# A change to a kernel

A Trainium2 kernel in raw Bass. Each change is traced through the code before it is run; then its result is given, and at the end why.

## The inputs

From the reference program:

~~~python
kernel_name = 'mk_rec_standalone_d1_rec_r8_14d24b'
~~~

The reference program's inputs, by name, type and shape:

~~~text
r_history_ids: int32 [512, 200]
r_history_mask: bool [512, 200]
r_target_ids: int32 [512]
L0_rec_emb: float32 [12500, 64]
L0_rec_W1a: float32 [256, 128]
L0_rec_b1a: float32 [128]
L0_rec_W2a: float32 [128, 1]
L0_rec_b2a: float32 [1]
L0_rec_W1p: float32 [256, 128]
L0_rec_b1p: float32 [128]
L0_rec_W2p: float32 [128, 1]
L0_rec_b2p: float32 [1]
~~~

## The kernel

This version passes the check below. Lines that stand in the diff are not repeated here, as marked.

~~~python
from contextlib import ExitStack
import concourse.bass as bass
from concourse import mybir
F32 = mybir.dt.float32
I32 = mybir.dt.int32
U32 = mybir.dt.uint32
ALU = mybir.AluOpType
ACT = mybir.ActivationFunctionType
AX = mybir.AxisListType
P = 128
CHUNK = 8
HALF = 4
RING = 4
BLOCK = RING * CHUNK
NEG_MASK = -3e38
NEG_START = -1e37
def din_attention(nc, ids, mask, target, emb, w1a, b1a, w2a, b2a, w1p, b1p, w2p, b2p, out):
    B, T = ids.shape
    V, D = emb.shape
    H = w1a.shape[1]
    G = B // P
    N = -(-T // BLOCK)
    K = G * N
    assert B == G * P and 2 * D == P and H == P and T % 2 == 0 and RING % 2 == 0
    with ExitStack() as ctx:
        def sb(name, shape, dt=F32):
            return ctx.enter_context(nc.sbuf_tensor(name, shape, dt))
        def psum(name, shape):
            return ctx.enter_context(nc.psum_tensor(name, shape, F32))
        def sem(name):
            return ctx.enter_context(nc.semaphore(name))
        raw_ids = sb("raw_ids", [P, G, T], I32)
        keys = sb("keys", [P, G, T])
        raw_target = sb("raw_target", [P, G], I32)
        wrap_target = sb("wrap_target", [P, G])
        target_idx = sb("target_idx", [P, G], U32)
        mask_u8 = sb("mask_u8", [P, G, T], mybir.dt.uint8)
        left = sb("left", [P, 2, T])
        top = sb("top", [P, 2, CHUNK])
# ... lines 40 to 50 stand in the diff
        saved_sum = sb("saved_sum", [P, G, D])
        saved_count = sb("saved_count", [P, G])
        saved_neg_max = sb("saved_neg_max", [P, G])
        ident = sb("ident", [P, P])
        w_feat = sb("w_feat", [P, H])
        w_diff = sb("w_diff", [D, H])
        w_target = sb("w_target", [D, H])
# ... lines 58 to 72 stand in the diff
        prob = sb("prob", [P, RING, CHUNK + 1])
        count = sb("count", [P, RING, CHUNK + 1])
# ... lines 75 to 91 stand in the diff
        top_ready, last_ready, removed = sem("top_ready"), sem("last_ready"), sem("removed")
        counted, lists_step, keys_kept = sem("counted"), sem("lists_step"), sem("keys_kept")
        left_max, left_sum, more_left_ready = sem("left_max"), sem("left_sum"), sem("more_left_ready")
        prob_counted, state_saved = sem("prob_counted"), sem("state_saved")
        target_in = sem("target_in")
        ids_in, mask_in = [sem("ids_in0"), sem("ids_in1")], [sem("mask_in0"), sem("mask_in1")]
        weights_in, out_stored = sem("weights_in"), sem("out_stored")
        zeroed, ident_ready = sem("zeroed"), sem("ident_ready")
# ... lines 100 to 113 stand in the diff
        pred_product, pred_relu_ready, logit_product = sem("pred_product"), sem("pred_relu_ready"), sem("logit_product")
        logits_ready = sem("logits_ready")
        WEIGHT_LOADS = 14
        block = ctx.enter_context(nc.Block())
        def needed(engine, level):
            return engine.value_load(more_left[0:1, bass.ds(level, 1)], min_val=0, max_val=1) != 0
        def further_levels(engine, compute):
            engine.wait_ge(more_left_ready, 1)
            with engine.If(needed(engine, 1)):
                with engine.Fori(1, N) as i:
                    with engine.If(needed(engine, i)):
                        compute(i)
                        engine.wait_ge(more_left_ready, i + 1)
                        engine.sem_inc(waited)
        @block.sync
        def _(sp):
            sp.dma_start(raw_target[:, :], target).then_inc(target_in, 16)
            for n, (lo, hi) in enumerate(((0, 1), (1, G))):
                rows = slice(lo * P, hi * P)
                sp.dma_start(raw_ids[:, lo:hi, :], ids[rows, :].rearrange("(g p) t -> p g t", p=P)
                             ).then_inc(ids_in[n], 16)
                sp.dma_start(mask_u8[:, lo:hi, :], mask[rows, :].rearrange("(g p) t -> p g t", p=P)
                             ).then_inc(mask_in[n], 16)
            for w1, feat_w, diff_w, target_w in ((w1a, w_feat, w_diff, w_target),
                                                 (w1p, wp_feat, wp_diff, wp_target)):
                sp.dma_start(feat_w[0:D, :], w1[0:D, :]).then_inc(weights_in, 16)
# ... lines 140 to 154 stand in the diff
        def _(pool):
            nc.gpsimd.memset(ones[:, :], 1.0).then_inc(ident_ready, 1)
            nc.gpsimd.memset(ident[:, :], 0.0).then_inc(zeroed, 1)
            pool.wait_ge(zeroed, 1)
            nc.gpsimd.affine_select(out=ident[:, :], in_=ident[:, :], compare_op=ALU.not_equal, fill=1.0,
                                    base=0, pattern=[[-1, P]], channel_multiplier=1).then_inc(ident_ready, 1)
            pool.wait_ge(target_idx_ready, 1)
            for g in range(G):
                pool.indirect_dma_start(t_rows[:, g, :], None, emb,
                                        bass.IndirectOffsetOnAxis(target_idx[:, g:g + 1], 0)
                                        ).then_inc(targets_gathered, 16)
            def gathers(k):
                for s in range(RING):
                    pool.wait_ge(idx_staged, k * RING + (s + 1))
                    pool.sem_inc(waited)
                    for j in range(CHUNK):
# ... lines 171 to 177 stand in the diff
            level(0)
            further_levels(pool, level)
        @block.tensor
        def _(pe):
            pe.wait_ge(ident_ready, 2)
            pe.wait_ge(targets_gathered, 16 * G)
            for g in range(G):
                last = nc.tensor.transpose(ps_misc[0:D, g * P:(g + 1) * P], t_rows[:, g, :], ident[:, :])
# ... lines 186 to 240 stand in the diff
        def _(act):
            def list_entries(k, s):
                r, half = k * RING + s, s % 2
                act.wait_ge(top_ready, r + 1)
                nc.scalar.copy(list_key[:, bass.ds(k * BLOCK + s * CHUNK, CHUNK)], top[:, half, :]
                               ).then_inc(counted, 1)
# ... lines 247 to 285 stand in the diff
        def _(dve):
            dve.wait_ge(target_in, 16)
            nc.vector.tensor_scalar(wrap_target[:, :], raw_target[:, :], 0, V, ALU.is_lt, ALU.mult
                                    ).then_inc(target_clamp, 1)
            dve.wait_ge(target_clamp, 1)
            nc.vector.tensor_tensor(wrap_target[:, :], wrap_target[:, :], raw_target[:, :], ALU.add
                                    ).then_inc(target_clamp, 1)
            dve.wait_ge(target_clamp, 2)
            nc.vector.tensor_scalar(target_idx[:, :], wrap_target[:, :], 0, V - 1, ALU.max, ALU.min
                                    ).then_inc(target_idx_ready, 1)
            flat_keys = keys[:, :, :].rearrange("p g t -> p (g t)")
            flat_ids = raw_ids[:, :, :].rearrange("p g t -> p (g t)")
            flat_mask = mask_u8[:, :, :].rearrange("p g t -> p (g t)")
            def make_keys(lo, hi, before):
                part = slice(lo * T, hi * T)
                nc.vector.tensor_scalar(flat_keys[:, part], flat_ids[:, part], 0, -V, ALU.is_lt, ALU.mult
                                        ).then_inc(keys_step, 1)
                dve.wait_ge(keys_step, before + 1)
                nc.vector.scalar_tensor_tensor(out=flat_keys[:, part], in0=flat_ids[:, part], scalar=-1.0,
                                               in1=flat_keys[:, part], op0=ALU.mult, op1=ALU.add
                                               ).then_inc(keys_step, 1)
                dve.wait_ge(keys_step, before + 2)
                nc.vector.tensor_scalar(flat_keys[:, part], flat_keys[:, part], 0, -(V - 1), ALU.min, ALU.max
                                        ).then_inc(keys_step, 1)
                dve.wait_ge(keys_step, before + 3)
                nc.vector.scalar_tensor_tensor(out=flat_keys[:, part], in0=flat_keys[:, part], scalar=float(V),
                                               in1=flat_mask[:, part], op0=ALU.add, op1=ALU.mult
                                               ).then_inc(keys_step, 1)
                dve.wait_ge(keys_step, before + 4)
            def list_round(k, s):
                r, half, other = k * RING + s, s % 2, (s + 1) % 2
                nc.vector.max(top[:, half, :], left[:, half, :]).then_inc(top_ready, 1)
                dve.wait_ge(top_ready, r + 1)
                last = top[:, half, CHUNK - 1:CHUNK]
                nc.vector.tensor_scalar(half_less_last[:, half:half + 1], last, -1.0, 0.5, ALU.mult, ALU.add
                                        ).then_inc(last_ready, 1)
                if not (isinstance(k, int) and r == 0):
                    dve.wait_ge(counted, r * 2)
                nc.vector.scalar_tensor_tensor(out=left[:, other, :], in0=left[:, half, :], scalar=last,
                                               in1=left[:, half, :], op0=ALU.is_lt, op1=ALU.mult
                                               ).then_inc(removed, 1)
                dve.wait_ge(removed, r + 1)
                dve.sem_inc(waited)
            def stage(s):
                nc.vector.scalar_tensor_tensor(out=idx[:, s * CHUNK:(s + 1) * CHUNK], in0=top[:, s % 2, :],
                                               scalar=1.0, in1=table_size[:, :], op0=ALU.max, op1=ALU.subtract,
                                               reverse1=True).then_inc(idx_staged, 1)
            def finish_lists(k):
                dve.wait_ge(counted, (k + 1) * (2 * RING))
                keys_of = list_key[:, bass.ds(k * BLOCK, BLOCK)]
                nc.vector.tensor_scalar(multiplicity[:, bass.ds(k * BLOCK, BLOCK)], keys_of, 0.0, None, ALU.is_gt
                                        ).then_inc(lists_step, 1)
                nc.vector.tensor_scalar(neg_bias[:, bass.ds(k * BLOCK, BLOCK)], keys_of, 0.0, -NEG_MASK,
                                        ALU.is_equal, ALU.mult).then_inc(lists_step, 1)
                nc.vector.tensor_scalar(copies[:, :], sign_sum[:, bass.ds(k * RING, RING)], 0.5,
                                        T / 2 - (CHUNK - 1), ALU.mult, ALU.add).then_inc(lists_step, 1)
                dve.wait_ge(lists_step, k * 4 + 3)
                lasts = multiplicity[:, bass.ds(k * BLOCK, BLOCK)].rearrange(
                    "p (c j) -> p c j", j=CHUNK)[:, :, CHUNK - 1]
# ... lines 345 to 372 stand in the diff
            nc.vector.memset(count[:, :, :], 1.0).then_inc(constants_ready, 1)
            nc.vector.memset(saved_sum[:, :, :], 0.0).then_inc(constants_ready, 1)
            nc.vector.memset(saved_count[:, :], 0.0).then_inc(constants_ready, 1)
# ... lines 376 to 466 stand in the diff
                                      hist[:, 0, CHUNK, 0, :]).then_inc(state_saved, 1)
                nc.vector.tensor_copy(saved_count[:, bass.ds(g, 1)], count[:, 0, CHUNK:CHUNK + 1]
# ... lines 469 to 493 stand in the diff
    from concourse import mybir as mb
    from concourse.bass_utils import run_bass_kernel_spmd
    nc = bacc.Bacc("TRN2", target_bir_lowering=False, num_devices=1)
    order = ["r_history_ids", "r_history_mask", "r_target_ids", "L0_rec_emb", "L0_rec_W1a", "L0_rec_b1a",
             "L0_rec_W2a", "L0_rec_b2a", "L0_rec_W1p", "L0_rec_b1p", "L0_rec_W2p", "L0_rec_b2p"]
    arrays, args = {}, []
    for name in order:
        a = np.ascontiguousarray(inputs[name])
        if name == "r_target_ids":
            a = np.ascontiguousarray(a.reshape(-1, P).T)
        arrays[name] = a
        args.append(nc.dram_tensor(name, a.shape, mb.dt.from_np(a.dtype), kind="ExternalInput").ap())
    out = nc.dram_tensor("logits_out", (inputs["r_target_ids"].shape[0],), mb.dt.float32,
                         kind="ExternalOutput").ap()
    din_attention(nc, *args, out)
    r = run_bass_kernel_spmd(nc, [arrays], core_ids=[0])
    return r.results[0]["logits_out"]
~~~

## The check

Each version is built for the chip and then run in the instruction-level simulator with its race detector on. The run must end, and the outputs must be finite and agree with the reference within bounds. A version can fail by a data race, a semaphore race, a deadlock, NaN or inf, wrong values, a read of memory that it has not written, or a refusal by the build. The simulator fills memory that was never written with NaN and refuses most reads of bytes that still belong to an earlier tile.

## Change 1, to the kernel above

~~~diff
--- before.py
+++ after.py
@@ -40,11 +40,11 @@
         half_less_last = sb("half_less_last", [P, 2])
         signs = sb("signs", [P, 2, T])
         table_size = sb("table_size", [P, CHUNK])
-        list_key = sb("list_key", [P, (K + 1) * BLOCK])
-        sign_sum = sb("sign_sum", [P, (K + 1) * RING])
+        list_key = sb("list_key", [P, K * BLOCK])
+        sign_sum = sb("sign_sum", [P, K * RING])
         copies = sb("copies", [P, RING])
-        multiplicity = sb("multiplicity", [P, (K + 1) * BLOCK])
-        neg_bias = sb("neg_bias", [P, (K + 1) * BLOCK])
+        multiplicity = sb("multiplicity", [P, K * BLOCK])
+        neg_bias = sb("neg_bias", [P, K * BLOCK])
         most_left = sb("most_left", [P, 1])
         ones = sb("ones", [P, 1])
         more_left = sb("more_left", [1, N + 1], I32)
@@ -58,15 +58,17 @@
         wp_feat = sb("wp_feat", [P, H])
         wp_diff = sb("wp_diff", [D, H])
         wp_target = sb("wp_target", [D, H])
-        w2a_row = sb("w2a_row", [P, H])
+        w2a_sb = sb("w2a_sb", [H, 1])
+        neg_w2a = sb("neg_w2a", [H, 1])
         w2p_sb = sb("w2p_sb", [H, 1])
-        b1a_row = sb("b1a_row", [P, H])
+        b1a_sb = sb("b1a_sb", [H, 1])
         b1p_sb = sb("b1p_sb", [H, 1])
         b2a_sb = sb("b2a_sb", [P, 1])
         b2p_sb = sb("b2p_sb", [1, 1])
         t_rows = sb("t_rows", [P, G, D])
         t_cols = sb("t_cols", [D, G, P])
-        c_row = sb("c_row", [P, G, H])
+        neg_c = sb("neg_c", [H, G, P])
+        row_bias = sb("row_bias", [P, G])
         idx = sb("idx", [P, BLOCK], U32)
         hist = sb("hist", [P, RING, CHUNK + 1, 2, D])
         neg_score = sb("neg_score", [P, RING, CHUNK + 1])
@@ -75,17 +77,17 @@
         prob_sum = sb("prob_sum", [P, CHUNK + 1])
         weighted = sb("weighted", [P, CHUNK + 1, D])
         feat = sb("feat", [P, 2, HALF, P])
-        hidden = sb("hidden", [P, 2, HALF, H])
-        relu_w2 = sb("relu_w2", [P, CHUNK, H])
-        neg_dot = sb("neg_dot", [P, RING, CHUNK])
+        hidden = sb("hidden", [H, 2, HALF, P])
+        group_bias = sb("group_bias", [P, 1])
         denom = sb("denom", [P, 1])
         inv = sb("inv", [P, 1])
-        user = sb("user", [P, 2, D])
-        user_feat = sb("user_feat", [P, P])
-        user_relu = sb("user_relu", [H, P])
+        user = sb("user", [P, G, 2, D])
+        user_feat = sb("user_feat", [P, G, P])
+        user_relu = sb("user_relu", [H, G, P])
         logits = sb("logits", [1, B])
         ps_h = psum("ps_h", [P, 2, HALF, P])
-        ps_hidden = psum("ps_hidden", [P, 2, HALF, H])
+        ps_hidden = psum("ps_hidden", [H, 2, HALF, P])
+        ps_score = psum("ps_score", [P, 2, 512])
         ps_misc = psum("ps_misc", [P, 512])
         ps_pred = psum("ps_pred", [P, 512])
         keys_step, keys_copied = sem("keys_step"), sem("keys_copied")
@@ -100,14 +102,15 @@
         target_clamp = sem("target_clamp")
         target_idx_ready, targets_gathered = sem("target_idx_ready"), sem("targets_gathered")
         weights_folded, targets_transposed = sem("weights_folded"), sem("targets_transposed")
-        t_cols_ready, c_row_product = sem("t_cols_ready"), sem("c_row_product")
-        c_row_ready, constants_ready, state_loaded = sem("c_row_ready"), sem("constants_ready"), sem("state_loaded")
+        t_cols_ready, c_product, neg_c_ready = sem("t_cols_ready"), sem("c_product"), sem("neg_c_ready")
+        row_product, row_bias_ready = sem("row_product"), sem("row_bias_ready")
+        constants_ready, state_loaded = sem("constants_ready"), sem("state_loaded")
         waited = sem("waited")
         idx_staged = sem("idx_staged")
-        gathered = [sem(f"gathered{s}") for s in range(RING)]
+        gathered = [sem(f"gathered{q}") for q in range(2 * RING)]
         product_ready = sem("product_ready")
         h_transposed, feat_ready, hidden_product = sem("h_transposed"), sem("feat_ready"), sem("hidden_product")
-        hidden_ready, dots_ready, w2a_negated = sem("hidden_ready"), sem("dots_ready"), sem("w2a_negated")
+        hidden_ready, scores_product, w2a_negated = sem("hidden_ready"), sem("scores_product"), sem("w2a_negated")
         neg_score_ready, max_ready, probs_ready = sem("neg_score_ready"), sem("max_ready"), sem("probs_ready")
         weighted_ready, sums_ready, denom_ready = sem("weighted_ready"), sem("sums_ready"), sem("denom_ready")
         user_ready, user_transposed, user_feat_ready = sem("user_ready"), sem("user_transposed"), sem("user_feat_ready")
@@ -140,15 +143,14 @@
                 sp.dma_start(target_w[:, :], w1[D:2 * D, :]).then_inc(weights_in, 16)
                 sp.dma_start(diff_w[:, :], w1[2 * D:3 * D, :]).then_inc(weights_in, 16)
                 sp.dma_start(feat_w[D:2 * D, :], w1[3 * D:4 * D, :]).then_inc(weights_in, 16)
-            sp.dma_start(w2a_row[:, :], w2a.rearrange("h a -> a h").broadcast_to([P, H])).then_inc(weights_in, 16)
+            sp.dma_start(w2a_sb[:, :], w2a).then_inc(weights_in, 16)
             sp.dma_start(w2p_sb[:, :], w2p).then_inc(weights_in, 16)
-            sp.dma_start(b1a_row[:, :], b1a.rearrange("(a h) -> a h", a=1).broadcast_to([P, H])
-                         ).then_inc(weights_in, 16)
+            sp.dma_start(b1a_sb[:, :], b1a.rearrange("(h a) -> h a", a=1)).then_inc(weights_in, 16)
             sp.dma_start(b1p_sb[:, :], b1p.rearrange("(h a) -> h a", a=1)).then_inc(weights_in, 16)
             sp.dma_start(b2a_sb[:, :], b2a.rearrange("(h a) -> h a", a=1).broadcast_to([P, 1])).then_inc(weights_in, 16)
             sp.dma_start(b2p_sb[:, :], b2p.rearrange("(h a) -> h a", a=1)).then_inc(weights_in, 16)
-            sp.wait_ge(logits_ready, G)
-            further_levels(sp, lambda i: sp.wait_ge(logits_ready, (i + 1) * G))
+            sp.wait_ge(logits_ready, 2)
+            further_levels(sp, lambda i: sp.wait_ge(logits_ready, (i + 1) * 2))
             sp.dma_start(out.rearrange("(a b) -> a b", a=1), logits[:, :]).then_inc(out_stored, 16)
             sp.wait_ge(out_stored, 16)
         @block.gpsimd
@@ -171,7 +173,7 @@
                         col = s * CHUNK + j
                         pool.indirect_dma_start(hist[:, s, j, 0, :], None, emb,
                                                 bass.IndirectOffsetOnAxis(idx[:, col:col + 1], 0)
-                                                ).then_inc(gathered[s], 16)
+                                                ).then_inc(gathered[2 * s + j // HALF], 16)
             def level(i):
                 with pool.Fori(0, G) as g:
                     gathers(i * G + g)
@@ -186,55 +188,66 @@
             last.then_inc(targets_transposed, 1)
             pe.wait_ge(weights_folded, 4)
             pe.wait_ge(t_cols_ready, 1)
+            nc.tensor.matmul(ps_pred[:, :], w_target[:, :], t_cols[:, :, :].rearrange("d g p -> d (g p)"),
+                             start=True, stop=True).then_inc(c_product, 1)
+            pe.wait_ge(neg_c_ready, 1)
             for g in range(G):
-                last = nc.tensor.matmul(ps_pred[:, g * H:(g + 1) * H], t_cols[:, g, :], w_target[:, :],
-                                        start=True, stop=True)
-            last.then_inc(c_row_product, 1)
-            pe.wait_ge(t_cols_ready, 1)
-            pe.wait_ge(c_row_ready, 1)
-            def chunks_of(k, g):
+                last = nc.tensor.matmul(ps_misc[:, g:g + 1], neg_c[:, g, :], w2a_sb[:, :], start=True, stop=True)
+            last.then_inc(row_product, 1)
+            pe.wait_ge(row_bias_ready, 1)
+            pe.wait_ge(w2a_negated, 1)
+            def chunk(k, s):
                 first = k * (2 * RING)
-                for s in range(RING):
-                    pe.wait_ge(gathered[s], (k + 1) * (16 * CHUNK))
-                    pe.wait_ge(product_ready, k * RING + (s + 1))
-                    for half in range(2):
-                        q = 2 * s + half
-                        if q >= 2:
-                            pe.wait_ge(feat_ready, first + (q - 1))
-                        for j in range(HALF):
-                            last = nc.tensor.transpose(
-                                ps_h[:, half, j, :],
-                                hist[:, s, half * HALF + j, :, :].rearrange("p a d -> p (a d)"), ident[:, :])
-                        last.then_inc(h_transposed, 1)
-                    for half in range(2):
-                        q = 2 * s + half
-                        pe.wait_ge(feat_ready, first + (q + 1))
-                        if q >= 2:
-                            pe.wait_ge(hidden_ready, first + (q - 1))
-                        for j in range(HALF):
-                            last = nc.tensor.matmul(ps_hidden[:, half, j, :], feat[:, half, j, :], w_feat[:, :],
-                                                    start=True, stop=True)
-                        last.then_inc(hidden_product, 1)
-                pe.wait_ge(user_ready, (k + 1) * 2)
-                nc.tensor.transpose(ps_misc[:, 0:P], user[:, :, :].rearrange("p a d -> p (a d)"), ident[:, :]
-                                    ).then_inc(user_transposed, 1)
-                nc.tensor.matmul(ps_pred[:, 0:P], wp_target[:, :],
-                                 t_cols[:, bass.ds(g, 1), :].rearrange("d a p -> d (a p)"), start=True, stop=False)
-                pe.wait_ge(user_feat_ready, k + 1)
-                nc.tensor.matmul(ps_pred[:, 0:P], wp_feat[:, :], user_feat[:, :],
+                for half in range(2):
+                    q = 2 * s + half
+                    pe.wait_ge(product_ready, first + (q + 1))
+                    for j in range(HALF):
+                        last = nc.tensor.transpose(
+                            ps_h[:, half, j, :],
+                            hist[:, s, half * HALF + j, :, :].rearrange("p a d -> p (a d)"), ident[:, :])
+                    last.then_inc(h_transposed, 1)
+                    pe.wait_ge(feat_ready, first + (q + 1))
+                    nc.tensor.matmul(ps_hidden[:, half, :, :].rearrange("h j p -> h (j p)"), w_feat[:, :],
+                                     feat[:, half, :, :].rearrange("f j p -> f (j p)"),
+                                     start=True, stop=True).then_inc(hidden_product, 1)
+                    pe.wait_ge(hidden_ready, first + (q + 1))
+                    for j in range(HALF):
+                        slot = half * HALF + j
+                        last = nc.tensor.matmul(ps_score[:, s % 2, slot:slot + 1], hidden[:, half, j, :],
+                                                neg_w2a[:, :], start=True, stop=True)
+                    last.then_inc(scores_product, 1)
+            def predict(i, lo, hi, before):
+                cols = slice(lo * P, hi * P)
+                pe.wait_ge(user_ready, i * (2 * G) + 2 * hi)
+                for g in range(lo, hi):
+                    last = nc.tensor.transpose(ps_misc[:, g * P:(g + 1) * P],
+                                               user[:, g, :, :].rearrange("p a d -> p (a d)"), ident[:, :])
+                last.then_inc(user_transposed, 1)
+                nc.tensor.matmul(ps_pred[:, cols], wp_target[:, :],
+                                 t_cols[:, lo:hi, :].rearrange("d g p -> d (g p)"), start=True, stop=False)
+                pe.wait_ge(user_feat_ready, before + 1)
+                nc.tensor.matmul(ps_pred[:, cols], wp_feat[:, :],
+                                 user_feat[:, lo:hi, :].rearrange("f g p -> f (g p)"),
                                  start=False, stop=True).then_inc(pred_product, 1)
-                pe.wait_ge(pred_relu_ready, k + 1)
-                nc.tensor.matmul(ps_misc[0:1, P:2 * P], w2p_sb[:, :], user_relu[:, :],
+                pe.wait_ge(pred_relu_ready, before + 1)
+                nc.tensor.matmul(ps_misc[0:1, cols], w2p_sb[:, :],
+                                 user_relu[:, lo:hi, :].rearrange("h g p -> h (g p)"),
                                  start=True, stop=True).then_inc(logit_product, 1)
             def level(i):
                 with pe.Fori(0, G - 1) as g:
-                    chunks_of(i * G + g, g)
+                    for s in range(RING):
+                        chunk(i * G + g, s)
+                k = i * G + (G - 1)
+                chunk(k, 0)
                 pe.wait_ge(left_max, i + 1)
-                pe.wait_ge(logits_ready, i * G + (G - 1))
                 nc.tensor.matmul(ps_misc[0:1, 0:1], most_left[:, :], ones[:, :], start=True, stop=True
                                  ).then_inc(left_sum, 1)
+                chunk(k, 1)
                 pe.wait_ge(more_left_ready, i + 1)
-                chunks_of(i * G + (G - 1), G - 1)
+                predict(i, 0, G - 1, i * 2)
+                chunk(k, 2)
+                chunk(k, 3)
+                predict(i, G - 1, G, i * 2 + 1)
             level(0)
             further_levels(pe, level)
         @block.scalar
@@ -247,39 +260,40 @@
                 act.wait_ge(last_ready, r + 1)
                 nc.scalar.activation(signs[:, half, :], left[:, half, :], ACT.Sign, bias=half_less_last[:, half:half + 1],
                                      accum_out=sign_sum[:, bass.ds(k * RING + s, 1)]).then_inc(counted, 1)
-            def chunks_of(k, g):
-                first = k * (2 * RING)
-                def probs(s):
-                    act.wait_ge(max_ready, k * RING + (s + 1))
-                    nc.scalar.activation(prob[:, s, :], neg_score[:, s, :], ACT.Exp, scale=-1.0,
-                                         bias=neg_score[:, (s + 1) % RING, CHUNK:CHUNK + 1]
-                                         ).then_inc(probs_ready, 1)
-                def features(q):
-                    act.wait_ge(h_transposed, first + (q + 1))
-                    if q >= 2:
-                        act.wait_ge(hidden_product, first + (q - 1))
-                    nc.scalar.copy(feat[:, q % 2, :, :], ps_h[:, q % 2, :, :]).then_inc(feat_ready, 1)
-                features(0)
-                for s in range(RING):
-                    features(2 * s + 1)
-                    if s + 1 < RING:
-                        list_entries(k + 1, s)
-                        features(2 * s + 2)
-                    probs(s)
-                act.wait_ge(user_transposed, k + 1)
-                nc.scalar.copy(user_feat[:, :], ps_misc[:, 0:P]).then_inc(user_feat_ready, 1)
-                list_entries(k + 1, RING - 1)
-                act.wait_ge(pred_product, k + 1)
-                nc.scalar.activation(user_relu[:, :], ps_pred[:, 0:P], ACT.Relu,
-                                     bias=b1p_sb[:, 0:1]).then_inc(pred_relu_ready, 1)
-                act.wait_ge(logit_product, k + 1)
-                nc.scalar.activation(logits[0:1, bass.ds(g * P, P)], ps_misc[0:1, P:2 * P], ACT.Identity,
+            def chunk(k, s, listing):
+                for half in range(2):
+                    act.wait_ge(h_transposed, k * (2 * RING) + (2 * s + half + 1))
+                    nc.scalar.copy(feat[:, half, :, :], ps_h[:, half, :, :]).then_inc(feat_ready, 1)
+                if listing:
+                    list_entries(k + 1, s)
+                act.wait_ge(max_ready, k * RING + (s + 1))
+                nc.scalar.activation(prob[:, s, :], neg_score[:, s, :], ACT.Exp, scale=-1.0,
+                                     bias=neg_score[:, (s + 1) % RING, CHUNK:CHUNK + 1]
+                                     ).then_inc(probs_ready, 1)
+            def predict(lo, hi, before):
+                cols = slice(lo * P, hi * P)
+                act.wait_ge(user_transposed, before + 1)
+                nc.scalar.copy(user_feat[:, lo:hi, :].rearrange("f g p -> f (g p)"), ps_misc[:, cols]
+                               ).then_inc(user_feat_ready, 1)
+                act.wait_ge(pred_product, before + 1)
+                nc.scalar.activation(user_relu[:, lo:hi, :].rearrange("h g p -> h (g p)"), ps_pred[:, cols],
+                                     ACT.Relu, bias=b1p_sb[:, 0:1]).then_inc(pred_relu_ready, 1)
+                act.wait_ge(logit_product, before + 1)
+                nc.scalar.activation(logits[0:1, cols], ps_misc[0:1, cols], ACT.Identity,
                                      bias=b2p_sb[0:1, 0:1]).then_inc(logits_ready, 1)
             def level(i):
-                with act.Fori(0, G) as g:
-                    chunks_of(i * G + g, g)
-            for s in range(RING):
-                list_entries(0, s)
+                for s in range(RING):
+                    list_entries(i * G, s)
+                with act.Fori(0, G - 1) as g:
+                    for s in range(RING):
+                        chunk(i * G + g, s, True)
+                k = i * G + (G - 1)
+                chunk(k, 0, False)
+                chunk(k, 1, False)
+                predict(0, G - 1, i * 2)
+                chunk(k, 2, False)
+                chunk(k, 3, False)
+                predict(G - 1, G, i * 2 + 1)
             level(0)
             further_levels(act, level)
         @block.vector
@@ -345,28 +359,30 @@
                 nc.vector.tensor_tensor(lasts, lasts, copies[:, :], ALU.mult).then_inc(lists_step, 1)
                 dve.wait_ge(lists_step, (k + 1) * 4)
                 dve.sem_inc(waited)
+            def list_first_group(k):
+                nc.vector.tensor_copy(left[:, 0, :], keys[:, 0, :]).then_inc(keys_copied, 1)
+                dve.wait_ge(keys_copied, k + 1)
+                dve.sem_inc(waited)
+                for s in range(RING):
+                    list_round(k, s)
+                    stage(s)
+                nc.vector.tensor_copy(keys[:, 0, :], left[:, 0, :]).then_inc(keys_kept, 1)
             nc.vector.memset(table_size[:, :], float(V)).then_inc(constants_ready, 1)
             dve.wait_ge(constants_ready, 1)
             dve.wait_ge(ids_in[0], 16)
             dve.wait_ge(mask_in[0], 16)
             make_keys(0, 1, 0)
-            nc.vector.tensor_copy(left[:, 0, :], keys[:, 0, :]).then_inc(keys_copied, 1)
-            dve.wait_ge(keys_copied, 1)
-            for s in range(RING):
-                list_round(0, s)
-                stage(s)
-            nc.vector.tensor_copy(keys[:, 0, :], left[:, 0, :]).then_inc(keys_kept, 1)
+            list_first_group(0)
             dve.wait_ge(ids_in[1], 16)
             dve.wait_ge(mask_in[1], 16)
             make_keys(1, G, 4)
-            finish_lists(0)
             dve.wait_ge(weights_in, 16 * WEIGHT_LOADS)
             for feat_w, diff_w, target_w in ((w_feat, w_diff, w_target), (wp_feat, wp_diff, wp_target)):
                 nc.vector.tensor_tensor(feat_w[0:D, :], feat_w[0:D, :], diff_w[:, :], ALU.add
                                         ).then_inc(weights_folded, 1)
                 nc.vector.tensor_tensor(target_w[:, :], target_w[:, :], diff_w[:, :], ALU.subtract
                                         ).then_inc(weights_folded, 1)
-            nc.vector.tensor_scalar(w2a_row[:, :], w2a_row[:, :], -1.0, None, ALU.mult).then_inc(w2a_negated, 1)
+            nc.vector.tensor_scalar(neg_w2a[:, :], w2a_sb[:, :], -1.0, None, ALU.mult).then_inc(w2a_negated, 1)
             dve.wait_ge(targets_transposed, 1)
             nc.vector.tensor_copy(t_cols[:, :, :].rearrange("d g p -> d (g p)"), ps_misc[0:D, :]
                                   ).then_inc(t_cols_ready, 1)
@@ -376,91 +392,96 @@
             nc.vector.memset(saved_neg_max[:, :], -NEG_START).then_inc(constants_ready, 1)
             nc.vector.memset(more_left[:, :], 0).then_inc(constants_ready, 1)
             dve.wait_ge(constants_ready, 6)
-            dve.wait_ge(c_row_product, 1)
-            nc.vector.tensor_tensor(c_row[:, :, :], ps_pred[:, :].rearrange("p (g h) -> p g h", g=G),
-                                    b1a_row[:, :].unsqueeze(1).broadcast_to([P, G, H]), ALU.add
-                                    ).then_inc(c_row_ready, 1)
-            dve.wait_ge(c_row_ready, 1)
-            dve.wait_ge(w2a_negated, 1)
-            def chunks_of(k, g, next_group):
-                first, chunks = k * (2 * RING), k * RING
-                nc.vector.tensor_copy(left[:, 0, :], keys[:, bass.ds(next_group, 1), :].rearrange("p a t -> p (a t)")
-                                      ).then_inc(keys_copied, 1)
+            dve.wait_ge(c_product, 1)
+            nc.vector.tensor_scalar(neg_c[:, :, :].rearrange("h g p -> h (g p)"), ps_pred[:, :], -1.0, b1a_sb[:, 0:1],
+                                    ALU.mult, ALU.subtract).then_inc(neg_c_ready, 1)
+            dve.wait_ge(row_product, 1)
+            nc.vector.tensor_scalar(row_bias[:, :], ps_misc[:, 0:G], b2a_sb[:, 0:1], None, ALU.subtract
+                                    ).then_inc(row_bias_ready, 1)
+            dve.wait_ge(row_bias_ready, 1)
+            def products(k, g, q):
+                s, slots = q // 2, slice(q % 2 * HALF, (q % 2 + 1) * HALF)
+                dve.wait_ge(gathered[q], (k + 1) * (16 * HALF))
+                nc.vector.tensor_tensor(hist[:, s, slots, 1, :], hist[:, s, slots, 0, :],
+                                        t_rows[:, bass.ds(g, 1), :].broadcast_to([P, HALF, D]),
+                                        ALU.mult).then_inc(product_ready, 1)
+            def hidden_max(k, g, q):
+                dve.wait_ge(hidden_product, k * (2 * RING) + (q + 1))
+                nc.vector.tensor_tensor(hidden[:, q % 2, :, :], ps_hidden[:, q % 2, :, :],
+                                        neg_c[:, bass.ds(g, 1), :].broadcast_to([H, HALF, P]), ALU.max
+                                        ).then_inc(hidden_ready, 1)
+            def load_state(k, g):
                 nc.vector.tensor_copy(hist[:, 0, CHUNK, 0, :], saved_sum[:, bass.ds(g, 1), :].rearrange(
                     "p a d -> p (a d)")).then_inc(state_loaded, 1)
                 nc.vector.tensor_copy(count[:, 0, CHUNK:CHUNK + 1], saved_count[:, bass.ds(g, 1)]
                                       ).then_inc(state_loaded, 1)
                 nc.vector.tensor_copy(neg_score[:, 0, CHUNK:CHUNK + 1], saved_neg_max[:, bass.ds(g, 1)]
                                       ).then_inc(state_loaded, 1)
-                def products(s):
-                    dve.wait_ge(gathered[s], (k + 1) * (16 * CHUNK))
-                    nc.vector.tensor_tensor(hist[:, s, 0:CHUNK, 1, :], hist[:, s, 0:CHUNK, 0, :],
-                                            t_rows[:, bass.ds(g, 1), :].broadcast_to([P, CHUNK, D]),
-                                            ALU.mult).then_inc(product_ready, 1)
-                def half_scores(q):
-                    half, slot = q % 2, q * HALF % CHUNK
-                    dve.wait_ge(hidden_product, first + (q + 1))
-                    nc.vector.tensor_tensor(hidden[:, half, :, :], ps_hidden[:, half, :, :],
-                                            c_row[:, bass.ds(g, 1), :].broadcast_to([P, HALF, H]), ALU.add
-                                            ).then_inc(hidden_ready, 1)
-                    dve.wait_ge(hidden_ready, first + (q + 1))
-                    for j in range(HALF):
-                        last = nc.vector.scalar_tensor_tensor(
-                            out=relu_w2[:, slot + j, :], in0=hidden[:, half, j, :], scalar=0.0,
-                            in1=w2a_row[:, :], op0=ALU.max, op1=ALU.mult,
-                            accum_out=neg_dot[:, q // 2, slot + j:slot + j + 1])
-                    last.then_inc(dots_ready, 1)
-                def maximum(s):
+                nc.vector.tensor_copy(group_bias[:, :], row_bias[:, bass.ds(g, 1)]).then_inc(state_loaded, 1)
+            def softmax(k, s):
+                done = k * RING + (s + 1)
+                if s == 0:
+                    dve.wait_ge(state_loaded, (k + 1) * 4)
+                    dve.sem_inc(waited)
+                dve.wait_ge(scores_product, k * (2 * RING) + (2 * s + 2))
+                nc.vector.scalar_tensor_tensor(
+                    out=neg_score[:, s, 0:CHUNK], in0=ps_score[:, s % 2, 0:CHUNK], scalar=group_bias[:, 0:1],
+                    in1=neg_bias[:, bass.ds(k * BLOCK + s * CHUNK, CHUNK)], op0=ALU.add, op1=ALU.add
+                    ).then_inc(neg_score_ready, 1)
+                dve.wait_ge(neg_score_ready, done)
+                nc.vector.tensor_reduce(neg_score[:, (s + 1) % RING, CHUNK:CHUNK + 1], neg_score[:, s, :],
+                                        AX.X, ALU.min).then_inc(max_ready, 1)
+                dve.wait_ge(probs_ready, done)
+                nc.vector.tensor_tensor(prob[:, s, 0:CHUNK], prob[:, s, 0:CHUNK],
+                                        multiplicity[:, bass.ds(k * BLOCK + s * CHUNK, CHUNK)], ALU.mult
+                                        ).then_inc(prob_counted, 1)
+                dve.wait_ge(prob_counted, done)
+                nc.vector.tensor_tensor(weighted[:, :, :], hist[:, s, :, 0, :],
+                                        prob[:, s, :].unsqueeze(2).broadcast_to([P, CHUNK + 1, D]), ALU.mult
+                                        ).then_inc(weighted_ready, 1)
+                nc.vector.tensor_tensor_reduce(
+                    out=prob_sum[:, :], in0=prob[:, s, :], in1=count[:, s, :], scale=1.0, scalar=0.0,
+                    op0=ALU.mult, op1=ALU.add,
+                    accum_out=count[:, (s + 1) % RING, CHUNK:CHUNK + 1]).then_inc(sums_ready, 1)
+                dve.wait_ge(weighted_ready, done)
+                nc.vector.tensor_reduce(hist[:, (s + 1) % RING, CHUNK, 0, :],
+                                        weighted[:, :, :].rearrange("p j d -> p d j"),
+                                        AX.X, ALU.add).then_inc(sums_ready, 1)
+                dve.wait_ge(sums_ready, done * 2)
+            def chunk(k, g, s, next_group):
+                hidden_max(k, g, 2 * s)
+                products(k, g, 2 * s + 1)
+                if s == 0:
+                    finish_lists(k)
+                if next_group is not None:
+                    next_keys = keys[:, bass.ds(next_group, 1), :].rearrange("p a t -> p (a t)")
                     if s == 0:
-                        dve.wait_ge(state_loaded, (k + 1) * 3)
-                    dve.wait_ge(dots_ready, first + (2 * s + 2))
-                    nc.vector.scalar_tensor_tensor(
-                        out=neg_score[:, s, 0:CHUNK], in0=neg_dot[:, s, :], scalar=b2a_sb[:, 0:1],
-                        in1=neg_bias[:, bass.ds(k * BLOCK + s * CHUNK, CHUNK)], op0=ALU.subtract, op1=ALU.add
-                        ).then_inc(neg_score_ready, 1)
-                    dve.wait_ge(neg_score_ready, chunks + (s + 1))
-                    nc.vector.tensor_reduce(neg_score[:, (s + 1) % RING, CHUNK:CHUNK + 1], neg_score[:, s, :],
-                                            AX.X, ALU.min).then_inc(max_ready, 1)
-                def running_sums(s):
-                    dve.wait_ge(probs_ready, chunks + (s + 1))
-                    nc.vector.tensor_tensor(prob[:, s, 0:CHUNK], prob[:, s, 0:CHUNK],
-                                            multiplicity[:, bass.ds(k * BLOCK + s * CHUNK, CHUNK)], ALU.mult
-                                            ).then_inc(prob_counted, 1)
-                    dve.wait_ge(prob_counted, chunks + (s + 1))
-                    nc.vector.tensor_tensor(weighted[:, :, :], hist[:, s, :, 0, :],
-                                            prob[:, s, :].unsqueeze(2).broadcast_to([P, CHUNK + 1, D]), ALU.mult
-                                            ).then_inc(weighted_ready, 1)
-                    nc.vector.tensor_tensor_reduce(
-                        out=prob_sum[:, :], in0=prob[:, s, :], in1=count[:, s, :], scale=1.0, scalar=0.0,
-                        op0=ALU.mult, op1=ALU.add,
-                        accum_out=count[:, (s + 1) % RING, CHUNK:CHUNK + 1]).then_inc(sums_ready, 1)
-                    dve.wait_ge(weighted_ready, chunks + (s + 1))
-                    nc.vector.tensor_reduce(hist[:, (s + 1) % RING, CHUNK, 0, :],
-                                            weighted[:, :, :].rearrange("p j d -> p d j"),
-                                            AX.X, ALU.add).then_inc(sums_ready, 1)
-                    dve.wait_ge(sums_ready, (chunks + (s + 1)) * 2)
-                products(0)
-                dve.wait_ge(keys_copied, k + 2)
-                dve.sem_inc(waited)
-                for s in range(RING):
-                    half_scores(2 * s)
-                    if s + 1 < RING:
-                        list_round(k + 1, s)
-                        products(s + 1)
-                    half_scores(2 * s + 1)
-                    maximum(s)
-                    running_sums(s)
-                    if s + 1 < RING:
-                        stage(s)
+                        nc.vector.tensor_copy(left[:, 0, :], next_keys).then_inc(keys_copied, 1)
+                        dve.wait_ge(keys_copied, k + 2)
+                        dve.sem_inc(waited)
+                    list_round(k + 1, s)
+                    if s == RING - 1:
+                        nc.vector.tensor_copy(next_keys, left[:, 0, :]).then_inc(keys_kept, 1)
+                hidden_max(k, g, 2 * s + 1)
+                if s + 1 < RING:
+                    products(k, g, 2 * s + 2)
+                elif next_group is not None:
+                    products(k + 1, next_group, 0)
+                softmax(k, s)
+                if next_group is not None:
+                    stage(s)
+            def finish_block(k, g):
                 nc.vector.tensor_scalar(denom[:, :], count[:, 0, CHUNK:CHUNK + 1], 1e-8, None, ALU.max
                                         ).then_inc(denom_ready, 1)
                 dve.wait_ge(denom_ready, k * 2 + 1)
                 nc.vector.reciprocal(inv[:, :], denom[:, :]).then_inc(denom_ready, 1)
                 dve.wait_ge(denom_ready, k * 2 + 2)
-                nc.vector.tensor_scalar(user[:, 0, :], hist[:, 0, CHUNK, 0, :], inv[:, 0:1], None, ALU.mult
+                nc.vector.tensor_scalar(user[:, bass.ds(g, 1), 0, :].rearrange("p a d -> p (a d)"),
+                                        hist[:, 0, CHUNK, 0, :], inv[:, 0:1], None, ALU.mult
                                         ).then_inc(user_ready, 1)
                 dve.wait_ge(user_ready, k * 2 + 1)
-                nc.vector.tensor_tensor(user[:, 1, :], user[:, 0, :],
+                nc.vector.tensor_tensor(user[:, bass.ds(g, 1), 1, :].rearrange("p a d -> p (a d)"),
+                                        user[:, bass.ds(g, 1), 0, :].rearrange("p a d -> p (a d)"),
                                         t_rows[:, bass.ds(g, 1), :].rearrange("p a d -> p (a d)"), ALU.mult
                                         ).then_inc(user_ready, 1)
                 nc.vector.tensor_copy(saved_sum[:, bass.ds(g, 1), :].rearrange("p a d -> p (a d)"),
@@ -469,25 +490,33 @@
                                       ).then_inc(state_saved, 1)
                 nc.vector.tensor_copy(saved_neg_max[:, bass.ds(g, 1)], neg_score[:, 0, CHUNK:CHUNK + 1]
                                       ).then_inc(state_saved, 1)
-                list_round(k + 1, RING - 1)
-                stage(RING - 1)
-                nc.vector.tensor_copy(keys[:, bass.ds(next_group, 1), :].rearrange("p a t -> p (a t)"), left[:, 0, :]
-                                      ).then_inc(keys_kept, 1)
-                finish_lists(k + 1)
                 dve.wait_ge(state_saved, (k + 1) * 3)
                 dve.sem_inc(waited)
-                dve.wait_ge(keys_kept, k + 2)
-                dve.sem_inc(waited)
             def level(i):
+                products(i * G, 0, 0)
                 with dve.Fori(0, G - 1) as g:
-                    chunks_of(i * G + g, g, g + 1)
+                    load_state(i * G + g, g)
+                    for s in range(RING):
+                        chunk(i * G + g, g, s, g + 1)
+                    finish_block(i * G + g, g)
+                    dve.wait_ge(keys_kept, i * G + g + 2)
+                    dve.sem_inc(waited)
+                k = i * G + (G - 1)
+                load_state(k, G - 1)
+                chunk(k, G - 1, 0, None)
                 nc.vector.tensor_reduce(most_left[:, :], flat_keys, AX.X, ALU.max).then_inc(left_max, 1)
+                chunk(k, G - 1, 1, None)
                 dve.wait_ge(left_sum, i + 1)
                 nc.vector.tensor_scalar(more_left[0:1, bass.ds(i + 1, 1)], ps_misc[0:1, 0:1], 0.0, None, ALU.is_gt
                                         ).then_inc(more_left_ready, 1)
-                chunks_of(i * G + (G - 1), G - 1, 0)
+                chunk(k, G - 1, 2, None)
+                chunk(k, G - 1, 3, None)
+                finish_block(k, G - 1)
+            def further_level(i):
+                list_first_group(i * G)
+                level(i)
             level(0)
-            further_levels(dve, level)
+            further_levels(dve, further_level)
 def kernel(**inputs):
     import numpy as np
     import concourse.bacc as bacc
~~~

### Trace

1. Hunks in order.
- Buffers: `list_key`, `sign_sum`, `multiplicity`, `neg_bias` shrink from K+1 blocks to K. `w2a_row`, `b1a_row`, `c_row`, `relu_w2`, `neg_dot` go; `w2a_sb`, `neg_w2a`, `b1a_sb`, `neg_c`, `row_bias`, `group_bias` come. `user`, `user_feat`, `user_relu` get a G axis; `hidden` and `ps_hidden` become [H, 2, HALF, P]; `ps_score` [P, 2, 512] is new.
- Semaphores: `gathered` becomes eight; `c_product`, `neg_c_ready`, `row_product`, `row_bias_ready`, `scores_product` are new.
- SP: two column loads; `logits_ready` counts 2 per level.
- Pool: increments `gathered[2 * s + j // HALF]`.
- PE: scores by matmul; `predict` covers several groups.
- ACT: per-chunk order, two predicts per level.
- DVE: `list_first_group`, per-half `products`, `hidden_max`, `softmax`, `finish_block`, new `level`.

2. PSUM space. The copy of `ps_misc[0:D, :]` (512 columns) into `t_cols` gives G*P = 512, so G = 4. Banks: `ps_h` 2, `ps_hidden` 2, `ps_score` 2, `ps_misc` 1, `ps_pred` 1, in all 8 of 8. It fits exactly. The hidden matmul writes HALF*P = 512 fp32, one bank, which the Trainium skill's PSUM page allows. SBUF gains about 4.5 KiB from the G axes and loses 4 KiB of `relu_w2` plus other rows, so there is no growth.

3. Does the algebra hold? `neg_c` = -1*ps_pred - b1a = -c. `hidden` = max(h, -c) = relu(h+c) - c. The score matmul with `neg_w2a` gives -w2·relu(h+c) + w2·c. `row_bias` = neg_c·w2a - b2a = -w2·c - b2a. The sum is -(w2·relu + b2a), which the removed code also formed from `neg_dot` minus b2a. Orientation: lhsT `hidden[:, half, j, :]` is [H, P] and rhs [H, 1], so [P, 1] lands in one column of `ps_score`. Correct.

4. Setup. PE writes `ps_pred` after `t_cols_ready`; DVE reads after `c_product`; PE waits `neg_c_ready`, then writes `ps_misc[:, 0:4]`, whose earlier reader (the `t_cols` copy) finished before `t_cols_ready`. DVE reads after `row_product`; PE waits `row_bias_ready` and `w2a_negated`. `w2a_sb` and `b1a_sb` are among 8 + 6 = 14 loads, which DVE awaits before `neg_c_ready`. Each engine operand is in a memory it can reach.

5. Gathers. Each `gathered[q]` gets 4*16 = 64 per block; `products` waits (k+1)*64: 64, 128, and so on. Can a later block's increments help? The next stage of that `idx` slice comes after DVE waited for both halves, so no. Each wait asks for the full count of all DMAs sharing the semaphore.

6. `product_ready`. Level 0: `products(0,0,0)` makes 1. At k=0, s=0: q=1 makes 2, q=2 makes 3; at s=3, q=7 makes 8, then `products(1, 1, 0)` makes 9. PE waits first+q+1: 1..8, then 9. For k=3 `next_group` is None, so the count ends at 32; level 1 starts with `products(4,0,0)` = 33, as PE asks. The early product needs `gathered[0]` at 128, fed by `stage(0)` at the end of `chunk(0, 0, 0, 1)`. That stage follows `weighted_ready` and `scores_product` for ring slot 0, so Pool's overwrite of that slot is ordered too.

7. Reuse of halves. PE waits `feat_ready` and `hidden_ready` for the same q before continuing, so `ps_h` and `ps_hidden` are evacuated before reuse. ACT rewrites `feat[half]` after `h_transposed` for q, issued behind the matmul of q-2, whose completion PE already learned through `hidden_ready`. DVE rewrites `hidden[half]` at q only after `softmax` of the preceding chunk waited `scores_product` through 2s. These hold across groups as well.

8. Bank conflict on `ps_score`? For s, PE writes bank s%2. DVE reads it after both halves (`scores_product` 2s+2), waits `neg_score_ready`, and only then issues later `hidden_max` instructions that release PE. The bank is also not revisited until s+2; group end s=3 (bank 1) is followed by s=0 (bank 0). Each column has one matmul with start=True, so cleared bits hurt no partial sum. No conflict.

9. Lists with only K blocks. Loop g = 0..2 lists k+1 = 1..3; `list_first_group` lists block 0. Level i starts at 4i, and the last block is K-1. ACT mirrors this: `list_entries(i*G, s)` first, then listing in the loop. `counted` is 8 after block 0, 32 after block 3; level 1's first round has r=16 and waits 32. `finish_lists(k)` waits 8(k+1), already supplied before group k. `keys_copied` is 1, then k+2, reaching 4; level 1 waits 5. `keys_kept` at g=2 is 4, so `most_left` reads settled keys.

10. Deadlock in one chunk? DVE issues `hidden_max(2s)` and `products(2s+1)` before listing. PE thus reaches the second transposes, ACT copies them, then lists, then waits `max_ready`. DVE's `list_round` asks only for earlier rounds' `counted`. After that `hidden_max(2s+1)`, `products`, `softmax` run; ACT has the list entry available, then the exponent. No cycle.
In the last group: PE chunk 0, `left_max`, `left_sum`, chunk 1; DVE chunk 1 then `left_sum` and `more_left_ready`; PE then `predict(0, 3, ...)`, with `user_ready` = 6 already reached by groups 0..2. ACT's order matches. The second predict waits 8, supplied by `finish_block(3)`.

11. The dropped `logits_ready` wait on PE: can `ps_misc` be rewritten while ACT reads logits? Predict 1's logit read precedes ACT's feature copies of chunk 2, and PE awaits those through `feat_ready` before predict 2. In the next level the left-sum matmul comes after whole chunks with the same waits. ScalarE's queue is strict FIFO per the PSUM page. The removed code already let a group's transpose follow the previous group's logit read through such a chain. Predict 1 itself waits `more_left_ready`, so DVE's read of the bank is over. `ps_pred` is guarded by `pred_relu_ready`.

12. State and counts. `state_loaded` gets 4 per group and `softmax` at s=0 waits 4(k+1) before `group_bias` is read. The next `group_bias` write follows `neg_score_ready`. `hist[:, 0, CHUNK, 0, :]`, `count` and `neg_score` state are saved and awaited by `state_saved` before the next load. SP's 2 per level matches two ACT increments. The masked bias 3e38 plus a modest score stays below the fp32 limit.

13. Operand legality: `neg_c`'s `tensor_scalar` mixes an immediate with a [P,1] pointer; the VectorE page describes both as scalar operands. `hidden_max` and the score read each have one PSUM tensor input.

14. Weighing: no fault was found. The riskiest new access is the matmul write into `ps_score` against DVE's read two chunks earlier; `dve.wait_ge(neg_score_ready, done)` ahead of the next `hidden_max` closes it. Next is `ps_misc` without its `logits_ready` wait, closed by `pe.wait_ge(feat_ready, first + (q + 1))` and ACT's FIFO. The forecast is a pass.

Verdict before the run: it passes the check (chance of passing: 85 in 100).

### Result

The version passed the check.

## Why change 1 passed

A near version failed with a semaphore race:

~~~text
SemaphoreRace: DVE (I-1564) waits for semaphore $136 gathered0 >= 64, which can be met by Pool (I-153) (incremented it to 16), Pool (I-156) (incremented it to 32), Pool (I-159) (incremented it to 48), Pool (I-162) (incremented it to 64) and also by Pool (I-165) (incremented it to 80), Pool (I-168) (incremented it to 96), Pool (I-171) (incremented it to 112), Pool (I-174) (incremented it to 128): on hardware the wait may pass after either.
~~~

From that version to this one:

~~~diff
--- before.py
+++ after.py
@@ -108,5 +108,5 @@
         waited = sem("waited")
         idx_staged = sem("idx_staged")
-        gathered = [sem(f"gathered{s}") for s in range(RING)]
+        gathered = [sem(f"gathered{q}") for q in range(2 * RING)]
         product_ready = sem("product_ready")
         h_transposed, feat_ready, hidden_product = sem("h_transposed"), sem("feat_ready"), sem("hidden_product")
@@ -174,5 +174,5 @@
                         pool.indirect_dma_start(hist[:, s, j, 0, :], None, emb,
                                                 bass.IndirectOffsetOnAxis(idx[:, col:col + 1], 0)
-                                                ).then_inc(gathered[s], 16)
+                                                ).then_inc(gathered[2 * s + j // HALF], 16)
             def level(i):
                 with pool.Fori(0, G) as g:
@@ -402,5 +402,5 @@
             def products(k, g, q):
                 s, slots = q // 2, slice(q % 2 * HALF, (q % 2 + 1) * HALF)
-                dve.wait_ge(gathered[s], k * (16 * CHUNK) + (16 * HALF * (q % 2 + 1)))
+                dve.wait_ge(gathered[q], (k + 1) * (16 * HALF))
                 nc.vector.tensor_tensor(hist[:, s, slots, 1, :], hist[:, s, slots, 0, :],
                                         t_rows[:, bass.ds(g, 1), :].broadcast_to([P, HALF, D]),
~~~

The change splits each chunk's gathers into two halves, and `products` now starts on the first half while the second may still be in flight. That is the easiest place to break. In `gathers` the eight DMAs of a ring slot are issued back to back, with no wait between the fourth and the fifth.

The near version kept one semaphore per slot, `gathered[s]`, and waited for `k * (16 * CHUNK) + (16 * HALF * (q % 2 + 1))`, which is 64 for k=0, q=0. Its message names `gathered0 >= 64`: the first four DMAs bring it to 64, but Pool I-165 to I-174, already in flight, raise the same semaphore to 128. The DMA page of the Trainium skill gives the rule: a DMA's engines finish independently, so with two DMAs in flight on one semaphore a later one's early increments can fill the count before an earlier one has landed.

This version increments `gathered[2 * s + j // HALF]` and waits `dve.wait_ge(gathered[q], (k + 1) * (16 * HALF))`. Four DMAs feed each semaphore per block, and the wait asks for all of them: 64, then 128. The next block's increments cannot interfere, since `stage(s)` comes after `softmax(k, s)`, behind DVE's waits for both halves.

The trace in hindsight. The forecast was right. Step 5 decided it: it asked whether later increments could help the wait, and closed that with the order of `stage` and the full count of 64 per block. The near version's message bears on exactly that count.

Step 7 holds: "ACT rewrites `feat[half]` after `h_transposed` for q, issued behind the matmul of q-2, whose completion PE already learned through `hidden_ready`" is sound, and "DVE rewrites `hidden[half]` at q only after `softmax` of the preceding chunk waited `scores_product` through 2s" holds with s as the current chunk: that wait is k*8 + 2(s-1) + 2 = k*8 + 2s, so it is correct.

The pass settles the simulator's view of the `ps_misc` reuse in step 11, not the chip's.

To carry over. When a consumer starts on part of a batch of DMAs already in flight, check that the part has its own semaphore and that the wait asks for every increment to it that is ordered neither after the wait nor after the increments that the wait counts.
